# A change to a kernel

A Trainium2 kernel in Tile for eight cores. Each change is traced through the code before it is run; then its result is given, and at the end why.

## The inputs

From the reference program:

~~~python
kernel_name = 'mk_decoder_preln_d1_seqx_r8_758483'
~~~

The reference program's inputs, by name, type and shape, before any split over the cores:

~~~text
x: bfloat16 [16, 56, 128]
ctx_768: bfloat16 [16, 1500, 96]
L0_attn_W_qkv: bfloat16 [128, 384]
L0_attn_b_qkv: bfloat16 [384]
L0_attn_W_out: bfloat16 [128, 128]
L0_attn_b_out: bfloat16 [128]
L0_xattn_Wq: bfloat16 [128, 1024]
L0_xattn_Wkv: bfloat16 [96, 2048]
L0_xattn_Wproj: bfloat16 [1024, 128]
L0_xattn_bproj: bfloat16 [128]
L0_ffn_gate_w: bfloat16 [8, 128]
L0_ffn_ln_gamma: bfloat16 [128]
L0_ffn_ln_beta: bfloat16 [128]
L0_ffn_fc1s: bfloat16 [8, 512, 128]
L0_ffn_b1s: bfloat16 [8, 512]
L0_ffn_fc2s: bfloat16 [8, 128, 512]
L0_ffn_b2s: bfloat16 [8, 128]
~~~

## The kernel

This version passes the check below. Lines that stand in the diff are not repeated here, as marked.

~~~python
import numpy as np
import ml_dtypes
import concourse.bass as bass
from concourse import mybir
F32 = mybir.dt.float32
BF = mybir.dt.bfloat16
FH = mybir.dt.float16
ALU = mybir.AluOpType
ACTF = mybir.ActivationFunctionType
AX = mybir.AxisListType
ENG = mybir.EngineType
EPS = 1e-5
ALL = [list(range(8))]
TIE = 2.0 ** -37
def input_shard_spec():
    m = ("core_a", "core_b", "hbm")
    return {
        "x": (m, None, None),
        "ctx_768": (m, None, None),
        "L0_xattn_Wq": (None, m),
        "L0_xattn_Wproj": (m, None),
        "L0_ffn_fc1s": (m, None, None),
        "L0_ffn_fc2s": (m, None, None),
        "L0_ffn_b1s": (m, None),
    }
def _consts():
    p = np.arange(128)
    c = np.zeros((128, 24), np.float32)
    for j in range(4):
        c[:, j] = ((p // 8) % 4 == j)
    c[:, 4] = p < 127
    c[:, 5] = p == 127
    for e in range(8):
        c[:, 8 + e] = ((p < 24) & (p % 8 == e)) | (p == 56) | (p == 57)
        c[:, 16 + e] = -1.0 * ((p >= 32) & (p < 56) & ((p - 32) % 8 == e))
    t = np.arange(896)
    idx = np.stack([-(t // 128) * 128 * TIE, -(t % 128) * TIE]).astype(ml_dtypes.bfloat16)
    own = np.zeros((8, 2, 128), np.float32)
    for r in range(8):
        i = 112 * r + np.where(p < 64, np.minimum(p, 55), 56 + np.minimum(p - 64, 55))
        own[r, 0], own[r, 1] = (i // 128) * 128 * TIE, (i % 128) * TIE
    own = np.repeat(own[:, :, None, :], 8, axis=2).astype(ml_dtypes.bfloat16)
    eo = np.zeros((128, 2, 56), np.float16)
    for b in range(2):
        for s in range(56):
            eo[64 * b + s, s % 2, 28 * b + s // 2] = 1
    return c, idx, own, eo
def kernel(tc, ins, outs):
    nc = tc.nc
    V, S, G, T, SY = nc.vector, nc.scalar, nc.gpsimd, nc.tensor, nc.sync
    out = outs[0]
    ins = {k: v[tuple(slice(None) for _ in v.shape)] for k, v in ins.items()}
    cnp, inp, onp, enp = _consts()
    ctab = nc.inline_tensor(cnp, name="ctab")
    itab = nc.inline_tensor(inp, name="itab")
# ... lines 56 to 68 stand in the diff
            with tc.collective(replica_groups=ALL, shared_outs=[dst], sems=1) as cc:
                (rv,) = cc.sems
# ... lines 71 to 121 stand in the diff
            rs = t([128, 1], F32, tag + "rs")
            V.bn_stats(st[:], src)
# ... lines 124 to 167 stand in the diff
        T.transpose(pw[:, 1, 0:96], wk2[:], ident[0:96, 0:96])
        T.transpose(pw[:, 2, 0:96], wv2[:], ident[0:96, 0:96])
# ... lines 170 to 246 stand in the diff
        SY.dma_start(EO[:], etab[:, :])
        spa = t([64, 8, 112], BF, "spa")
        G.memset(spa[0:32], 0.0)
        G.memset(spa[32:64], 1.0)
        SY.dma_start(spa[56:58].rearrange("p r f -> p (r f)"), itab[:, :])
# ... lines 252 to 386 stand in the diff
        S.copy(x2T[:], pxt[:])
        st3 = t([128, 6], F32, "st3")
        mv3 = t([128, 2], F32, "mv3")
        V.bn_stats(st3[:], x2[:])
        V.bn_aggr(mv3[:], st3[:])
        ve3 = t([128, 2], F32, "ve3")
        V.tensor_scalar(ve3[:, 0:1], mv3[:, 1:2], EPS, None, op0=ALU.add)
        V.tensor_scalar(ve3[:, 1:2], mv3[:, 1:2], 1.0 + EPS, EPS * EPS, op0=ALU.mult, op1=ALU.add)
        rs3 = t([128, 2], F32, "rs3")
# ... lines 396 to 425 stand in the diff
        V.tensor_tensor(xu[:], x2[:], u[:], ALU.add)
# ... lines 427 to 492 stand in the diff
        SY.dma_start(ov, every[:])
~~~

## The check

Each version is built for the chip and then run in the instruction-level simulator with its race detector on. The run must end, and the outputs must be finite and agree with the reference within bounds. A version can fail by a data race, a semaphore race, a deadlock, NaN or inf, wrong values, a read of memory that it has not written, or a refusal by the build. The simulator fills memory that was never written with NaN and refuses most reads of bytes that still belong to an earlier tile. Tile gives a tile its slot at its first write; tiles of one tag take their slots in the order in which the code first writes them, while other ready work may be reordered; a deadlock over slots is found when the kernel is built.

## Change 1, to the kernel above

~~~diff
--- before.py
+++ after.py
@@ -56,13 +56,13 @@
     otab = nc.inline_tensor(onp, name="otab")
     etab = nc.inline_tensor(enp.reshape(128, 112), name="etab")
     with tc.sbuf_pool(name="sb", bufs=1) as sb, tc.psum_pool(name="ps", bufs=1) as ps, \
-            tc.manual_schedule(engines={ENG.PE, ENG.DVE, ENG.Activation, ENG.SP}):
+            tc.manual_schedule(engines={ENG.PE, ENG.DVE, ENG.Activation, ENG.SP, ENG.Pool}):
         def t(shape, dt, name, tag=None, bufs=None):
             return sb.tile(shape, dt, name=name, tag=tag or name, bufs=bufs or 1)
-        def psS(name, dt=F32, p=128):
-            return ps.tile([p, 2, 512], F32, name=name, tag="S", bufs=2)
-        def psO(name):
-            return ps.tile([128, 2, 512], F32, name=name, tag="O", bufs=1)
+        def psS(name, shape=(128, 2, 512), dt=F32):
+            return ps.tile(list(shape), dt, name=name, tag="S", bufs=2)
+        def psO(i, name, shape=(128, 512), dt=F32):
+            return ps.tile(list(shape), dt, name=name, tag=f"O{i}", bufs=1)
         def psM(shape, dt, name):
             return ps.tile(shape, dt, name=name, tag="M", bufs=2)
         def gather(dst, src):
@@ -71,51 +71,61 @@
                 cc.remote_dma_broadcast_einops(dst, src, remote_sem=rv, repeat="R p f -> S p R f")
                 cc.wait_inc(rv, 16, acquire=[dst])
         xs = t([128, 128], BF, "xs")
-        V.memset(xs[:], 0.0)
-        SY.dma_start(xs[0:56, :], ins["x"][0])
-        S.dma_start(xs[64:120, :], ins["x"][1])
+        xflat = ins["x"].rearrange("b s d -> (b s) d")
+        V.memset(xs[96:128, :], 0.0)
+        SY.dma_start(xs[0:64, :], xflat[0:64])
+        S.dma_start(xs[64:120, :], xflat[56:112])
+        cst = t([128, 24], F32, "cst")
+        SY.dma_start(cst[:], ctab[:, :])
         wqkv = t([128, 384], BF, "wqkv")
         S.dma_start(wqkv[:], ins["L0_attn_W_qkv"][:, :])
-        cst = t([128, 24], F32, "cst")
-        SY.dma_start(cst[:], ctab[:, :])
         wq2 = t([128, 128], BF, "wq2")
         SY.dma_start(wq2[:], ins["L0_xattn_Wq"][:, :])
+        wp2 = t([128, 128], BF, "wp2")
+        SY.dma_start(wp2[:], ins["L0_xattn_Wproj"][:, :])
         S.preload_act_table(ACTF.Exp)
         ident = t([128, 128], BF, "ident")
         V.memset(ident[:], 1.0)
+        rows = t([3, 128], BF, "rows")
+        rowp = t([1, 256], BF, "rowp")
         G.affine_select(out=ident[:], in_=ident[:], pattern=[[-1, 128]], compare_op=ALU.is_equal, fill=0.0, base=0, channel_multiplier=1)
-        rowp = t([1, 640], BF, "rowp")
-        G.dma_start(rowp[:, 0:384], ins["L0_attn_b_qkv"].unsqueeze(0))
+        G.dma_start(rows[:], ins["L0_attn_b_qkv"].rearrange("(a b) -> a b", a=3))
+        y1 = [t([125, 12, 97], BF, f"y{b}") for b in range(2)]
+        G.memset(y1[0][:, :, 96:97], 1.0)
+        P1 = t([128, 904], BF, "P1")
+        G.memset(P1[:, 896:904], 1.0)
         pid = G.partition_id()
         identh = t([128, 128], FH, "identh")
         mhalf = t([128, 1], F32, "mhalf")
         V.memset(mhalf[:], -0.5)
         ones1 = t([1, 128], BF, "ones1")
         V.memset(ones1[:], 1.0)
-        tm1 = t([1, 128], BF, "tm1")
-        V.memset(tm1[:], 1.0)
-        V.memset(tm1[:].rearrange("p (b s) -> p b s", b=2)[:, :, 56:64], 0.0)
         v9 = t([128, 16, 9], FH, "v9")
-        V.memset(v9[:, :, 8:9], 0.0)
+        V.memset(v9[:], 0.0)
         V.memset(v9[0:56, :, 8:9], 1.0)
         V.memset(v9[64:120, :, 8:9], 1.0)
+        oT = t([96, 2, 16, 64], FH, "oT")
+        V.memset(oT[:, :, :, 56:64], 0.0)
         V.tensor_copy(identh[:], ident[:])
-        wp2 = t([128, 128], BF, "wp2")
-        SY.dma_start(wp2[:], ins["L0_xattn_Wproj"][:, :])
         wout = t([128, 128], BF, "wout")
-        y1 = [t([125, 12, 97], BF, f"y{b}") for b in range(2)]
         ysrc = [ins["ctx_768"][b].rearrange("(p t) c -> p t c", t=12) for b in range(2)]
-        G.memset(y1[0][:, :, 96:97], 1.0)
-        SY.dma_start(wout[:], ins["L0_attn_W_out"][:, :])
         SY.dma_start(y1[0][0:112, :, 0:96], ysrc[0][0:112])
         SY.dma_start(y1[0][112:125, :, 0:96], ysrc[0][112:125])
+        SY.dma_start(wout[:], ins["L0_attn_W_out"][:, :])
         f1 = t([128, 4, 128], BF, "f1")
         SY.dma_start(f1[:], ins["L0_ffn_fc1s"][0].rearrange("(c p) d -> p c d", p=128))
         f2 = t([128, 512], BF, "f2")
         SY.dma_start(f2[:], ins["L0_ffn_fc2s"][0])
+        rows2 = t([2, 128], BF, "rows2")
+        SY.dma_start(rows2[0:1, :], ins["L0_ffn_ln_gamma"].unsqueeze(0))
+        SY.dma_start(rows2[1:2, :], ins["L0_ffn_ln_beta"].unsqueeze(0))
+        g8 = t([8, 128], BF, "g8")
+        SY.dma_start(g8[:], ins["L0_ffn_gate_w"][:, :])
+        b1r = t([1, 512], BF, "b1r")
+        SY.dma_start(b1r[:], ins["L0_ffn_b1s"])
         wk2 = t([96, 128], BF, "wk2")
         wv2 = t([96, 128], BF, "wv2")
-        def rstd_of(src, tag):
+        def norm(src, tag):
             st = t([128, 6], F32, tag + "st")
             mv = t([128, 2], F32, tag + "mv")
             ve = t([128, 1], F32, tag + "ve")
@@ -124,44 +134,50 @@
             V.bn_aggr(mv[:], st[:])
             V.tensor_scalar(ve[:], mv[:, 1:2], EPS, None, op0=ALU.add)
             G.tensor_tensor(rs[:], ve[:], mhalf[:], ALU.pow)
-            return mv, rs
-        def norm(src, tag):
-            mv, rs = rstd_of(src, tag)
             xn = t([128, 128], FH, tag + "xn")
             V.tensor_scalar(xn[:], src, mv[:, 0:1], rs[:], op0=ALU.subtract, op1=ALU.mult)
             return xn
         xn = norm(xs[:], "l1")
         G.dma_start(wk2[:], ins["L0_xattn_Wkv"][:, bass.ds(pid * 128, 128)])
         G.dma_start(wv2[:], ins["L0_xattn_Wkv"][:, bass.ds(pid * 128 + 1024, 128)])
-        G.dma_start(rowp[:, 384:512], ins["L0_attn_b_out"].unsqueeze(0))
+        G.dma_start(rowp[:, 0:128], ins["L0_attn_b_out"].unsqueeze(0))
+        G.dma_start(rowp[:, 128:256], ins["L0_xattn_bproj"].unsqueeze(0))
+        pr = psS("pr", (128, 3), BF)
+        T.transpose(pr[:], rows[:], ident[0:3, 0:3])
+        cols = t([128, 5], F32, "cols")
+        S.copy(cols[:, 0:3], pr[:])
+        cq = t([128, 1], F32, "cq")
+        S.activation(cq[:], cols[:, 0:1], ACTF.Copy, scale=cst[:, 3:4])
         pt = psM([128, 128], FH, "pt1")
         T.transpose(pt[:], xn[:], identh[:])
         xnT = t([128, 128], FH, "xnT")
         V.tensor_copy(xnT[:], pt[:])
-        pqk = psM([128, 2, 128], F32, "pqk")
-        for i in range(2):
-            T.matmul(pqk[:, i, :], lhsT=wqkv[:, 128 * i:128 * i + 128], rhs=xnT[:], start=True, stop=False)
-            T.matmul(pqk[:, i, :], lhsT=rowp[:, 128 * i:128 * i + 128], rhs=ones1[:], start=False, stop=True)
+        pq_ = psM([128, 128], F32, "pq_")
+        T.matmul(pq_[:], lhsT=wqkv[:, 0:128], rhs=xnT[:], start=True, stop=True)
+        pk_ = psO(0, "pk_", (128, 128))
+        T.matmul(pk_[:], lhsT=wqkv[:, 128:256], rhs=xnT[:], start=True, stop=True)
+        pq2 = psO(1, "pq2", (128, 128))
+        T.matmul(pq2[:], lhsT=wqkv[:, 0:128], rhs=xnT[:], start=True, stop=True)
         pv = psM([128, 128], F32, "pv")
-        T.matmul(pv[:], lhsT=xnT[:], rhs=wqkv[:, 256:384], start=True, stop=False)
-        T.matmul(pv[:], lhsT=tm1[:], rhs=rowp[:, 256:384], start=False, stop=True)
-        qm = t([128, 4, 128], FH, "qm")
+        T.matmul(pv[:], lhsT=xnT[:], rhs=wqkv[:, 256:384], start=True, stop=True)
+        qm = t([128, 3, 128], FH, "qm")
+        qm3 = t([128, 128], FH, "qm3")
         kT = t([128, 128], FH, "kT")
-        for j in range(3):
-            V.tensor_scalar(qm[:, j, :], pqk[:, 0, :], cst[:, j:j + 1], None, op0=ALU.mult)
-        S.activation(qm[:, 3, :], pqk[:, 0, :], ACTF.Copy, scale=cst[:, 3:4])
-        S.copy(kT[:], pqk[:, 1, :])
+        V.scalar_tensor_tensor(out=qm[:], in0=pq_[:].unsqueeze(1).to_broadcast([128, 3, 128]), scalar=cols[:, 0:1],
+                               in1=cst[:, 0:3].unsqueeze(2).to_broadcast([128, 3, 128]), op0=ALU.add, op1=ALU.mult)
+        S.activation(kT[:], pk_[:], ACTF.Identity, bias=cols[:, 1:2])
+        S.activation(qm3[:], pq2[:], ACTF.Identity, scale=cst[:, 3:4], bias=cq[:])
         V.tensor_copy(v9[:, :, 0:8], pv[:].rearrange("p (h d) -> p h d", d=8))
-        P1 = t([128, 904], BF, "P1")
-        G.memset(P1[:, 896:904], 1.0)
         for half in range(2):
             s1 = psS(f"s1{half}")
             for g2 in range(2):
                 g = half * 2 + g2
+                gr = slice(32 * g, 32 * g + 32)
                 for b in range(2):
-                    T.matmul(s1[64 * b:64 * b + 64, g2, 0:224].rearrange("p (j q) -> p j q", j=4),
-                             lhsT=kT[32 * g:32 * g + 32, 64 * b:64 * b + 64],
-                             rhs=qm[32 * g:32 * g + 32, :, 64 * b:64 * b + 56], start=True, stop=True)
+                    T.matmul(s1[64 * b:64 * b + 64, g2, 0:168].rearrange("p (j q) -> p j q", j=3),
+                             lhsT=kT[gr, 64 * b:64 * b + 64], rhs=qm[gr, :, 64 * b:64 * b + 56], start=True, stop=True)
+                    T.matmul(s1[64 * b:64 * b + 64, g2, 168:224],
+                             lhsT=kT[gr, 64 * b:64 * b + 64], rhs=qm3[gr, 64 * b:64 * b + 56], start=True, stop=True)
             S.activation(P1[:, half * 448:half * 448 + 448].rearrange("p (g c) -> p g c", g=2), s1[:, :, 0:224], ACTF.Exp)
         pw = psM([128, 3, 128], BF, "pw")
         T.transpose(pw[:, 0, :], wq2[:], ident[:])
@@ -170,77 +186,95 @@
         wT = t([128, 3, 128], BF, "wT")
         V.tensor_copy(wT[:, 0, :], pw[:, 0, :])
         V.tensor_copy(wT[:, 1:3, 0:96], pw[:, 1:3, 0:96])
-        pam = psO("pam")
+        pam = [psO(i, f"pam{i}") for i in range(2)]
+        aw = t([128, 2, 96], FH, "aw")
+        mw = t([96, 2, 128], FH, "mw")
         for i in range(2):
             r = slice(64 * i, 64 * i + 64)
-            T.matmul(pam[:, i, 0:96], lhsT=wT[r, 0, :], rhs=wT[r, 1, 0:96], start=True, stop=True)
+            T.matmul(pam[i][:, 0:96], lhsT=wT[r, 0, :], rhs=wT[r, 1, 0:96], start=True, stop=True)
         for i in range(2):
             r = slice(64 * i, 64 * i + 64)
-            T.matmul(pam[0:96, i, 128:256], lhsT=wT[r, 2, 0:96], rhs=wp2[r, :], start=True, stop=True)
-        aw = t([128, 2, 96], FH, "aw")
-        V.tensor_copy(aw[:], pam[:, :, 0:96])
-        mw = t([96, 2, 128], FH, "mw")
-        S.copy(mw[:], pam[0:96, :, 128:256])
+            T.matmul(pam[i][0:96, 128:256], lhsT=wT[r, 2, 0:96], rhs=wp2[r, :], start=True, stop=True)
+        V.tensor_copy(aw[:, 0, :], pam[0][:, 0:96])
+        V.tensor_copy(aw[:, 1, :], pam[1][:, 0:96])
+        S.copy(mw[:, 0, :], pam[0][0:96, 128:256])
+        S.copy(mw[:, 1, :], pam[1][0:96, 128:256])
+        awa = t([128, 8, 192], FH, "awa")
+        mwa = t([96, 8, 256], FH, "mwa")
+        gather(awa[:], aw[:].rearrange("p a c -> p (a c)"))
+        gather(mwa[:], mw[:].rearrange("p a c -> p (a c)"))
+        G.memset(y1[1][:, :, 95:97], 1.0)
+        SY.dma_start(y1[1][0:112, :, 0:96], ysrc[1][0:112])
+        SY.dma_start(y1[1][112:125, :, 0:96], ysrc[1][112:125])
         o1 = psM([128, 16, 9], F32, "o1")
         for h in range(16):
             for b in range(2):
                 T.matmul(o1[64 * b:64 * b + 64, h, :], lhsT=P1[64 * b:64 * b + 64, h * 56:h * 56 + 64],
                          rhs=v9[64 * b:64 * b + 64, h, :], start=True, stop=True)
-        awa = t([128, 8, 192], FH, "awa")
-        mwa = t([96, 8, 256], FH, "mwa")
-        gather(awa[:], aw[:].rearrange("p a c -> p (a c)"))
+        yT = [t([96, 12, 128], BF, f"yT{b}") for b in range(2)]
+        def ytrans(b, eng):
+            py = psS(f"py{b}", (96, 2, 8, 128), BF)
+            for k in range(12):
+                T.transpose(py[:, k // 6, k % 6, 0:125], y1[b][:, k, 0:96], ident[0:125, 0:125])
+            (eng.copy if eng is S else eng.tensor_copy)(yT[b][:, :, 0:125].rearrange("p (a k) c -> p a k c", a=2), py[:, :, 0:6, 0:125])
+        ytrans(0, S)
         rc1 = t([128, 16], F32, "rc1")
         V.reciprocal(rc1[:], o1[:, :, 8])
-        V.tensor_scalar(rc1[:], rc1[:], float(1.0 / np.sqrt(128.0)), None, op0=ALU.mult)
         on1 = t([128, 16, 8], FH, "on1")
         V.tensor_tensor(on1[:], o1[:, :, 0:8], rc1[:].unsqueeze(2).to_broadcast([128, 16, 8]), ALU.mult)
         pa = psM([128, 128], FH, "pa")
         T.transpose(pa[:], on1[:].rearrange("p h d -> p (h d)"), identh[:])
         aT = t([128, 128], FH, "aT")
-        V.tensor_copy(aT[:], pa[:])
+        V.tensor_scalar(aT[:], pa[:], cols[:, 2:3], float(1.0 / np.sqrt(128.0)), op0=ALU.add, op1=ALU.mult)
         po = psM([128, 128], F32, "po")
-        T.matmul(po[:], lhsT=ones1[:], rhs=rowp[:, 384:512], start=True, stop=False)
+        T.matmul(po[:], lhsT=ones1[:], rhs=rowp[:, 0:128], start=True, stop=False)
         T.matmul(po[:], lhsT=aT[:], rhs=wout[:], start=False, stop=True)
         x1 = t([128, 128], F32, "x1")
         V.tensor_tensor(x1[:], po[:], xs[:], ALU.add)
-        yT = [t([96, 12, 128], BF, f"yT{b}") for b in range(2)]
-        def ytrans(b, lo, hi):
-            py = psM([96, 8, 128], BF, f"py{b}{lo}")
-            for k in range(lo, hi):
-                T.transpose(py[:, k - lo, 0:125], y1[b][:, k, 0:96], ident[0:125, 0:125])
-            return py
-        def ycopy(eng, b, lo, hi, py):
-            (eng.copy if eng is S else eng.tensor_copy)(yT[b][:, lo:hi, 0:125], py[:, 0:hi - lo, 0:125])
+        C1 = t([128, 128], FH, "C1")
+        G.affine_select(out=C1[:], in_=ident[:], pattern=[[0, 128]], compare_op=ALU.not_equal, fill=-1.0, base=-127, channel_multiplier=1)
+        identf = t([128, 128], F32, "identf")
+        G.tensor_copy(identf[:], ident[:])
+        e127 = t([1, 128], BF, "e127")
+        G.memset(e127[:], 0.0)
+        G.memset(e127[:, 127:128], 1.0)
         xn2 = norm(x1[:], "l2")
-        py0 = ytrans(0, 0, 4)
-        ycopy(S, 0, 0, 4, py0)
+        LW = t([128, 128], FH, "LW")
+        fT = t([128, 1024], FH, "fT")
+        fraw = t([128, 512], BF, "fraw")
+        fw = t([128, 8, 1024], FH, "fw")
+        pf = psS("pf", (128, 2, 1024), BF)
+        for c in range(4):
+            T.transpose(pf[:, 0, 128 * c:128 * c + 128], f1[:, c, :], ident[:])
+        for c in range(4):
+            T.transpose(pf[:, 1, 128 * c:128 * c + 128], f2[:, 128 * c:128 * c + 128], ident[:])
+        S.copy(fraw[:], pf[:, 0, 0:512])
+        S.copy(fT[:, 512:1024], pf[:, 1, 0:512])
+        pr2 = psO(0, "pr2", (128, 2), BF)
+        T.transpose(pr2[:], rows2[:], ident[0:2, 0:2])
+        S.copy(cols[:, 3:5], pr2[:])
+        gm = t([8, 1], F32, "gm")
+        gc = t([8, 128], F32, "gc")
+        gT = t([128, 8], F32, "gT")
         pt2 = psM([128, 128], FH, "pt2")
         T.transpose(pt2[:], xn2[:], identh[:])
         xn2T = t([128, 128], FH, "xn2T")
         V.tensor_copy(xn2T[:], pt2[:])
-        qT = t([96, 2, 896], FH, "qT")
-        pq = [psS("pq0"), psO("pq1")]
+        ytrans(1, S)
+        qT = [[t([96, 448], FH, f"qT{b}{i}") for i in range(2)] for b in range(2)]
         for b in range(2):
-            for h in range(16):
-                T.matmul(pq[b][0:96, h // 8, (h % 8) * 56:(h % 8) * 56 + 56], lhsT=awa[:, h // 2, 96 * (h % 2):96 * (h % 2) + 96],
-                         rhs=xn2T[:, 64 * b:64 * b + 56], start=True, stop=True)
-            if b == 0:
-                V.tensor_copy(qT[:, 0, 0:448], pq[0][0:96, 0, 0:448])
-                S.copy(qT[:, 0, 448:896], pq[0][0:96, 1, 0:448])
-        V.tensor_copy(qT[:, 1, 0:448], pq[1][0:96, 0, 0:448])
-        V.tensor_copy(qT[:, 1, 448:896], pq[1][0:96, 1, 0:448])
-        gather(mwa[:], mw[:].rearrange("p a c -> p (a c)"))
-        G.memset(y1[1][:, :, 95:97], 1.0)
-        SY.dma_start(y1[1][0:112, :, 0:96], ysrc[1][0:112])
-        SY.dma_start(y1[1][112:125, :, 0:96], ysrc[1][112:125])
-        G.dma_start(rowp[:, 512:640], ins["L0_xattn_bproj"].unsqueeze(0))
-        rows2 = t([2, 128], BF, "rows2")
-        SY.dma_start(rows2[0:1, :], ins["L0_ffn_ln_gamma"].unsqueeze(0))
-        SY.dma_start(rows2[1:2, :], ins["L0_ffn_ln_beta"].unsqueeze(0))
-        b1r = t([1, 512], BF, "b1r")
-        SY.dma_start(b1r[:], ins["L0_ffn_b1s"])
-        g8 = t([8, 128], BF, "g8")
-        SY.dma_start(g8[:], ins["L0_ffn_gate_w"][:, :])
+            for i in range(2):
+                pq = psM([96, 448], F32, f"pq{b}{i}") if b == 0 else psO(i, f"pq{b}{i}", (96, 448))
+                for k in range(8):
+                    h = 8 * i + k
+                    T.matmul(pq[:, k * 56:k * 56 + 56], lhsT=awa[:, h // 2, 96 * (h % 2):96 * (h % 2) + 96],
+                             rhs=xn2T[:, 64 * b:64 * b + 56], start=True, stop=True)
+                if b == 0 and i == 1:
+                    S.copy(qT[b][i][:], pq[:])
+                else:
+                    V.tensor_copy(qT[b][i][:], pq[:])
+        V.tensor_scalar(LW[:], C1[:], cols[:, 3:4], None, op0=ALU.mult)
+        V.tensor_copy(LW[:, 127:128], cols[:, 4:5])
         b2r = t([1, 1024], BF, "b2r")
         SY.dma_start(b2r[:], ins["L0_ffn_b2s"].rearrange("e d -> (e d)").unsqueeze(0))
         EO = t([128, 112], FH, "EO")
@@ -252,135 +286,82 @@
         sel = t([64, 8, 128], BF, "sel")
         G.tensor_copy(sel[:], cst[0:64, 8:16].unsqueeze(2).to_broadcast([64, 8, 128]))
         G.dma_start(sel[58:60].rearrange("p a b -> p (a b)"), otab[bass.ds(pid, 1)].rearrange("r i e f -> (r i) (e f)"))
-        identf = t([128, 128], F32, "identf")
-        G.tensor_copy(identf[:], ident[:])
         EF = t([128, 112], F32, "EF")
         G.tensor_copy(EF[:], EO[:])
-        e127 = t([1, 128], BF, "e127")
-        G.memset(e127[:], 0.0)
-        G.memset(e127[:, 127:128], 1.0)
-        C1 = t([128, 128], FH, "C1")
-        G.affine_select(out=C1[:], in_=ident[:], pattern=[[0, 128]], compare_op=ALU.not_equal, fill=-1.0, base=-127, channel_multiplier=1)
-        LW = t([128, 128], FH, "LW")
-        gm = t([8, 1], F32, "gm")
-        gc = t([8, 128], F32, "gc")
-        gT = t([128, 8], F32, "gT")
-        cols = t([128, 2], F32, "cols")
-        fT = t([128, 1024], FH, "fT")
-        fraw = t([128, 512], BF, "fraw")
-        fw = t([128, 8, 1024], FH, "fw")
-        hs = [t([128, 2, 8, 64], FH, f"hs{i}") for i in range(2)]
-        for i in range(2):
+        hs = [t([128, 4, 2, 64], FH, f"hs{i}") for i in range(3)]
+        for i in range(3):
             G.memset(hs[i][:, :, :, 56:64], 0.0)
         def side(i):
-            if i == 0:
-                py = ytrans(0, 4, 12)
-                ycopy(V, 0, 4, 12, py)
-            elif i == 3:
-                pr = psM([128, 2], BF, "pr")
-                T.transpose(pr[:], rows2[:], ident[0:2, 0:2])
-                V.tensor_copy(cols[:], pr[:])
-                V.tensor_scalar(LW[:], C1[:], cols[:, 0:1], None, op0=ALU.mult)
-                V.tensor_copy(LW[:, 127:128], cols[:, 1:2])
-                pf = psM([128, 512], BF, "pf1")
-                for c in range(4):
-                    T.transpose(pf[:, 128 * c:128 * c + 128], f1[:, c, :], ident[:])
-                V.tensor_copy(fraw[:], pf[:])
-            elif i == 4:
-                pf = psM([128, 512], BF, "pf2")
-                for c in range(4):
-                    T.transpose(pf[:, 128 * c:128 * c + 128], f2[:, 128 * c:128 * c + 128], ident[:])
-                V.tensor_copy(fT[:, 512:1024], pf[:])
-            elif i == 5:
-                pf = psM([128, 512], F32, "pf3")
-                T.matmul(pf[:], lhsT=LW[:], rhs=fraw[:], start=True, stop=False)
-                T.matmul(pf[:], lhsT=e127[:], rhs=b1r[:], start=False, stop=True)
-                V.tensor_copy(fT[:, 0:512], pf[:])
+            if i == 3:
+                pf3 = psM([128, 512], F32, "pf3")
+                T.matmul(pf3[:], lhsT=LW[:], rhs=fraw[:], start=True, stop=False)
+                T.matmul(pf3[:], lhsT=e127[:], rhs=b1r[:], start=False, stop=True)
+                V.tensor_copy(fT[:, 0:512], pf3[:])
                 gather(fw[:], fT[:])
-            elif i == 7:
-                py = ytrans(1, 0, 8)
-                ycopy(V, 1, 0, 8, py)
-            elif i == 8:
-                py = ytrans(1, 8, 12)
-                ycopy(V, 1, 8, 12, py)
-            elif i == 9:
                 V.reduce_sum(gm[:], g8[:], axis=AX.X)
                 V.tensor_scalar(gm[:], gm[:], 1.0 / 128.0, None, op0=ALU.mult)
                 V.tensor_scalar(gc[:], g8[:], gm[:], None, op0=ALU.subtract)
+            elif i == 6:
                 pgc = psM([128, 8], F32, "pgc")
                 T.transpose(pgc[:], gc[:], identf[0:8, 0:8])
                 V.tensor_copy(gT[:], pgc[:])
-        x2 = t([128, 128], F32, "x2")
         on = [t([128, 7, 96], FH, f"on{b}") for b in range(2)]
-        oT = [t([96, 904], FH, f"oT{b}") for b in range(2)]
-        rc = [t([128, 7], F32, f"rc{b}") for b in range(2)]
+        rc = [[t([128, 4 - i], F32, f"rc{b}{i}") for i in range(2)] for b in range(2)]
         oo = {}
         Ps = {}
         def smm(b, k):
             s2 = psS(f"s2{b}_{k}")
             for i in range(2):
-                T.matmul(s2[0:125, i, 0:448], lhsT=yT[b][:, k, 0:125], rhs=qT[:, b, 448 * i:448 * i + 448], start=True, stop=True)
-            P = t([125, 896], BF, f"P{b}_{k}", tag="P", bufs=5)
+                T.matmul(s2[0:125, i, 0:448], lhsT=yT[b][:, k, 0:125], rhs=qT[b][i][:], start=True, stop=True)
+            P = t([125, 896], BF, f"P{b}_{k}", tag="P", bufs=6)
             S.activation(P[:].rearrange("p (a c) -> p a c", a=2), s2[0:125, :, 0:448], ACTF.Exp, scale=0.125)
             Ps[b, k] = P
         def pvmm(b, k):
             if k == 0:
-                oo[b] = psO(f"oo{b}")
+                oo[b] = [psO(i, f"oo{b}{i}") for i in range(2)]
             P = Ps.pop((b, k))
             for j in range(7):
                 bank, col = (0, j) if j < 4 else (1, j - 4)
-                T.matmul(oo[b][:, bank, col * 97:col * 97 + 97], lhsT=P[:, 128 * j:128 * j + 128], rhs=y1[b][:, k, :],
+                T.matmul(oo[b][bank][:, col * 97:col * 97 + 97], lhsT=P[:, 128 * j:128 * j + 128], rhs=y1[b][:, k, :],
                          start=(k == 0 and j in (0, 4)), stop=(k == 11), skip_group_check=True)
         def normalize(b):
-            o3 = [oo[b][:, bank, 0:97 * n].rearrange("p (j c) -> p j c", c=97) for bank, n in ((0, 4), (1, 3))]
-            V.reciprocal(rc[b][:, 0:4], o3[0][:, :, 96])
-            V.reciprocal(rc[b][:, 4:7], o3[1][:, :, 96])
-            V.tensor_tensor(on[b][:, 0:4, :], o3[0][:, :, 0:96], rc[b][:, 0:4].unsqueeze(2).to_broadcast([128, 4, 96]), ALU.mult)
-            if b == 0:
-                V.tensor_tensor(on[b][:, 4:7, :], o3[1][:, :, 0:96], rc[b][:, 4:7].unsqueeze(2).to_broadcast([128, 3, 96]), ALU.mult)
-            else:
-                for j in range(3):
-                    S.activation(on[b][:, 4 + j, :], o3[1][:, j, 0:96], ACTF.Copy, scale=rc[b][:, 4 + j:5 + j])
-        def otrans(b):
-            pot = psM([96, 896], FH, f"pot{b}")
-            for j in range(7):
-                T.transpose(pot[:, 128 * j:128 * j + 128], on[b][:, j, :], identh[:])
-            if b == 0:
-                V.tensor_copy(oT[b][:, 0:896], pot[:])
-            else:
-                V.tensor_copy(oT[b][:, 0:512], pot[:, 0:512])
-                S.copy(oT[b][:, 512:896], pot[:, 512:896])
-        def project(b):
-            px = psM([128, 128], F32, f"px{b}")
-            rr = slice(64 * b, 64 * b + 64)
-            T.matmul(px[rr, :], lhsT=ones1[:, 0:64], rhs=rowp[:, 512:640], start=True, stop=False)
-            for h in range(16):
-                T.matmul(px[rr, :], lhsT=oT[b][:, h * 56:h * 56 + 64], rhs=mwa[:, h // 2, 128 * (h % 2):128 * (h % 2) + 128],
-                         start=False, stop=(h == 15))
-            V.tensor_tensor(x2[rr, :], px[rr, :], x1[rr, :], ALU.add)
-        for b in range(2):
-            G.memset(oT[b][:, 896:904], 0.0)
+            for i, lo, n in ((0, 0, 4), (1, 4, 3)):
+                o3 = oo[b][i][:, 0:97 * n].rearrange("p (j c) -> p j c", c=97)
+                V.reciprocal(rc[b][i][:], o3[:, :, 96])
+                V.tensor_tensor(on[b][:, lo:lo + n, :], o3[:, :, 0:96], rc[b][i][:].unsqueeze(2).to_broadcast([128, n, 96]), ALU.mult)
         pend = []
         for i in range(24):
             b, k = divmod(i, 12)
             smm(b, k)
             pend.append((b, k))
-            lag = 2 if i < 13 else 3
+            lag = 2 if i < 12 else 4
             while len(pend) > lag:
                 pvmm(*pend.pop(0))
-                if (b, k) and pend and pend[0] == (1, 0):
+                if pend[0] == (1, 0):
                     normalize(0)
             side(i)
-            if i == 16:
-                otrans(0)
-            if i == 18:
-                project(0)
         for bk in pend:
             pvmm(*bk)
         S.preload_act_table(ACTF.Gelu_apprx_tanh)
+        pot0 = psM([96, 896], FH, "pot0")
+        for j in range(7):
+            T.transpose(pot0[:, 128 * j:128 * j + 128], on[0][:, j, :], identh[:])
+        S.copy(oT[:, 0, :, 0:56], pot0[:].rearrange("p (h s) -> p h s", s=56))
         normalize(1)
-        otrans(1)
-        project(1)
+        pota = psM([96, 512], FH, "pota")
+        for j in range(4):
+            T.transpose(pota[:, 128 * j:128 * j + 128], on[1][:, j, :], identh[:])
+        V.tensor_copy(oT[:, 1, 0:9, 0:56], pota[:, 0:504].rearrange("p (h s) -> p h s", s=56))
+        potb = psS("potb", (96, 512), FH)
+        for j in range(3, 7):
+            T.transpose(potb[:, 128 * j - 384:128 * j - 256], on[1][:, j, :], identh[:])
+        S.copy(oT[:, 1, 9:16, 0:56], potb[:, 120:512].rearrange("p (h s) -> p h s", s=56))
+        px = psM([128, 128], F32, "px")
+        T.matmul(px[:], lhsT=ones1[:], rhs=rowp[:, 128:256], start=True, stop=False)
+        for h in range(16):
+            T.matmul(px[:], lhsT=oT[:, :, h, :], rhs=mwa[:, h // 2, 128 * (h % 2):128 * (h % 2) + 128], start=False, stop=(h == 15))
+        x2 = t([128, 128], F32, "x2")
+        V.tensor_tensor(x2[:], px[:], x1[:], ALU.add)
         pxt = psM([128, 128], F32, "pxt")
         T.transpose(pxt[:], x2[:], identf[:])
         x2T = t([128, 128], F32, "x2T")
@@ -396,30 +377,31 @@
         G.tensor_tensor(rs3[:], ve3[:], mhalf[:].to_broadcast([128, 2]), ALU.pow)
         pg = psM([128, 8], F32, "pg")
         T.matmul(pg[:], lhsT=x2T[:], rhs=gT[:], start=True, stop=True)
-        oe = psO("oe")
+        oe = [psO(i, f"oe{i}") for i in range(2)]
         for i in range(2):
-            T.matmul(oe[:, i, :], lhsT=ones1[:], rhs=b2r[:, 512 * i:512 * i + 512], start=True, stop=False, skip_group_check=True)
+            T.matmul(oe[i][:], lhsT=ones1[:], rhs=b2r[:, 512 * i:512 * i + 512], start=True, stop=False, skip_group_check=True)
         v3 = t([128, 3, 8], F32, "v3")
         th = t([128, 8], F32, "th")
         S.activation(th[:], pg[:], ACTF.Tanh, scale=rs3[:, 0:1])
         z = t([128, 128], FH, "z")
         V.tensor_scalar(z[:], x2[:], mv3[:, 0:1], rs3[:, 1:2], op0=ALU.subtract, op1=ALU.mult)
+        pz = psM([128, 128], FH, "pz")
+        T.transpose(pz[:], z[:], identh[:])
+        zT = t([128, 128], FH, "zT")
+        S.activation(zT[:], pz[:], ACTF.Identity, scale=cst[:, 4:5], bias=cst[:, 5:6])
         V.tensor_scalar(v3[:, 0, :], th[:], 1.0, 0.5, op0=ALU.add, op1=ALU.mult)
         vb = v3[:].rearrange("p a e -> p (a e)").bitcast(BF).rearrange("p (n two) -> p n two", two=2)[:, :, 1]
         V.tensor_tensor(v3[:, 1, :], v3[:, 0, :], vb[:, 0:8], ALU.subtract)
         V.tensor_tensor(v3[:, 2, :], v3[:, 1, :], vb[:, 8:16], ALU.subtract)
-        pz = psM([128, 128], FH, "pz")
-        T.transpose(pz[:], z[:], identh[:])
-        zT = t([128, 128], FH, "zT")
-        S.activation(zT[:], pz[:], ACTF.Identity, scale=cst[:, 4:5], bias=cst[:, 5:6])
         psp = psM([64, 128], BF, "psp")
         T.transpose(psp[0:24, :], vb, ident[:])
         T.transpose(psp[32:56, :], vb, ident[:])
-        spT = t([24, 112], BF, "spT")
-        V.tensor_copy(spT[:].rearrange("p (b s) -> p b s", b=2), psp[0:24, :].rearrange("p (b s) -> p b s", b=2)[:, :, 0:56])
-        gather(spa[0:24], spT[:])
-        V.tensor_tensor(sel[32:56], psp[32:56, :].unsqueeze(1).to_broadcast([24, 8, 128]),
-                        cst[32:56, 16:24].unsqueeze(2).to_broadcast([24, 8, 128]), ALU.mult)
+        spT = t([64, 128], BF, "spT")
+        V.tensor_copy(spT[0:24, 0:112].rearrange("p (b s) -> p b s", b=2), psp[0:24, :].rearrange("p (b s) -> p b s", b=2)[:, :, 0:56])
+        gather(spa[0:24], spT[0:24, 0:112])
+        V.tensor_copy(spT[32:56, :], psp[32:56, :])
+        for e in range(8):
+            V.tensor_scalar(sel[32:56, e, :], spT[32:56, :], cst[32:56, 16 + e:17 + e], None, op0=ALU.mult)
         u = t([128, 128], F32, "u")
         xu = t([128, 128], F32, "xu")
         V.tensor_scalar(u[:], x2[:], mv3[:, 0:1], rs3[:, 0:1], op0=ALU.subtract, op1=ALU.mult)
@@ -427,66 +409,91 @@
         Ev = t([128, 8, 112], FH, "Ev")
         for e in range(8):
             G.tensor_scalar(Ev[:, e, :], EO[:], v3[:, 0, e:e + 1], None, op0=ALU.mult)
-        oes = t([128, 8, 128], FH, "oes")
+        oes = [t([128, 4, 128], FH, f"oes{i}") for i in range(2)]
         zv = zT[:].rearrange("p (b s) -> p b s", b=2)[:, :, 0:56]
-        def fc1(p):
-            ph = psS(f"ph{p}")
-            for e2 in range(2):
-                for c in range(4):
-                    T.matmul(ph[:, e2, 112 * c:112 * c + 112].rearrange("p (b s) -> p b s", b=2),
-                             lhsT=fw[:, 2 * p + e2, 128 * c:128 * c + 128], rhs=zv, start=True, stop=True)
-            S.activation(hs[p % 2][:, :, :, 0:56], ph[:, :, 0:448].rearrange("p a (c s) -> p a c s", s=56), ACTF.Gelu_apprx_tanh)
-        def fc2(p):
-            for e2 in range(2):
-                e = 2 * p + e2
-                hh = hs[p % 2][:, e2].rearrange("p (c b) s -> p c (b s)", b=2)
-                for c in range(4):
-                    T.matmul(oe[:, e // 4, (e % 4) * 128:(e % 4) * 128 + 128], lhsT=hh[:, c, :], rhs=fw[:, e, 512 + 128 * c:640 + 128 * c],
-                             start=False, stop=(c == 3), skip_group_check=True)
-        rank = t([128, 8], F32, "rank")
-        dw = t([128, 8, 112], FH, "dw")
+        def fc1(e):
+            ph = psM([128, 448], F32, f"ph{e}")
+            for c in range(4):
+                T.matmul(ph[:, 112 * c:112 * c + 112].rearrange("p (b s) -> p b s", b=2),
+                         lhsT=fw[:, e, 128 * c:128 * c + 128], rhs=zv, start=True, stop=True)
+            S.activation(hs[e % 3][:, :, :, 0:56], ph[:].rearrange("p (c b s) -> p c b s", b=2, s=56), ACTF.Gelu_apprx_tanh)
+        def fc2(e):
+            for c in range(4):
+                T.matmul(oe[e // 4][:, (e % 4) * 128:(e % 4) * 128 + 128], lhsT=hs[e % 3][:, c].rearrange("p b s -> p (b s)"),
+                         rhs=fw[:, e, 512 + 128 * c:640 + 128 * c], start=False, stop=(c == 3), skip_group_check=True)
+        rank = [t([128, 1], F32, f"rank{e}") for e in range(8)]
+        dw = [t([128, 112], FH, f"dw{e}") for e in range(8)]
+        acts = (4, 6)
+        dds = {}
         def dmm(e):
-            dd = psS(f"dd{e}")
+            dds[e] = psS(f"dd{e}")
             for i in range(2):
-                T.matmul(dd[:, i, 0:448], lhsT=sel[:, e, :], rhs=spa[:, 4 * i:4 * i + 4, :], start=True, stop=True)
-            return dd
-        def rk(e, dd, act):
-            jk = t([128, 2, 448], BF, f"jk{e}", tag="jka" if act else "jkv", bufs=2)
+                T.matmul(dds[e][:, i, 0:448], lhsT=sel[:, e, :], rhs=spa[:, 4 * i:4 * i + 4, :], start=True, stop=True)
+        def rk(e):
+            dd = dds.pop(e)
+            act = e in acts
+            jk = t([128, 2, 448], BF, f"jk{e}", tag="jka" if act else "jkv", bufs=1)
             if act:
-                S.activation(jk[:], dd[:, :, 0:448], ACTF.Sign, accum_out=rank[:, e:e + 1])
+                S.activation(jk[:], dd[:, :, 0:448], ACTF.Sign, accum_out=rank[e][:])
             else:
-                V.tensor_scalar(jk[:], dd[:, :, 0:448], 0.0, None, op0=ALU.is_gt, op1=ALU.add, accum_out=rank[:, e:e + 1])
-        def weigh(e, act):
-            V.scalar_tensor_tensor(out=dw[:, e, :], in0=rank[:, e:e + 1].to_broadcast([128, 112]), scalar=-672.0 if act else 111.5,
+                V.tensor_scalar(jk[:], dd[:, :, 0:448], 0.0, None, op0=ALU.is_gt, op1=ALU.add, accum_out=rank[e][:])
+        def weigh(e):
+            V.scalar_tensor_tensor(out=dw[e][:], in0=rank[e][:].to_broadcast([128, 112]), scalar=-672.0 if e in acts else 111.5,
                                    in1=Ev[:, e, :], op0=ALU.is_lt, op1=ALU.mult)
-        fc1(0)
-        fc1(1)
-        fc2(0)
-        fc1(2)
-        fc2(1)
-        fc1(3)
-        fc2(2)
-        V.tensor_copy(oes[:, 0:4, :], oe[:, 0, :].rearrange("p (e d) -> p e d", e=4))
-        fc2(3)
-        S.copy(oes[:, 4:8, :], oe[:, 1, :].rearrange("p (e d) -> p e d", e=4))
-        res = psM([56, 2, 128], F32, "res")
+        for e in range(5):
+            fc1(e)
+            if e >= 1:
+                fc2(e - 1)
+        dmm(0)
+        rk(0)
+        dmm(1)
+        rk(1)
+        V.tensor_copy(oes[0][:], oe[0][:].rearrange("p (e d) -> p e d", e=4))
+        fc1(5)
+        fc2(4)
+        fc1(6)
+        fc2(5)
+        dmm(2)
+        rk(2)
+        fc1(7)
+        fc2(6)
+        fc2(7)
+        S.copy(oes[1][:], oe[1][:].rearrange("p (e d) -> p e d", e=4))
+        weigh(0)
+        weigh(1)
+        dmm(3)
+        rk(3)
+        dmm(4)
+        rk(4)
+        res = [psM([56, 128], F32, f"res{i}") for i in range(2)]
         for i in range(2):
-            T.matmul(res[:, i, :], lhsT=EF[:, 56 * i:56 * i + 56], rhs=xu[:], start=(i == 0), stop=False, skip_group_check=True)
-        def comb(e, stop):
+            T.matmul(res[i][:], lhsT=EF[:, 56 * i:56 * i + 56], rhs=xu[:], start=True, stop=False, skip_group_check=True)
+        def comb(e, stop=False):
             for i in range(2):
-                T.matmul(res[:, i, :], lhsT=dw[:, e, 56 * i:56 * i + 56], rhs=oes[:, e, :], start=False, stop=stop, skip_group_check=True)
-        acts = (1, 3, 5)
-        for e in range(8):
-            dd = dmm(e)
-            rk(e, dd, e in acts)
-            if e >= 2:
-                comb(e - 2, False)
-            weigh(e, e in acts)
-        comb(6, False)
+                T.matmul(res[i][:], lhsT=dw[e][:, 56 * i:56 * i + 56], rhs=oes[e // 4][:, e % 4, :], start=False, stop=stop, skip_group_check=True)
+        comb(0)
+        comb(1)
+        weigh(2)
+        weigh(3)
+        dmm(5)
+        rk(5)
+        dmm(6)
+        rk(6)
+        comb(2)
+        comb(3)
+        weigh(4)
+        dmm(7)
+        rk(7)
+        weigh(5)
+        weigh(6)
+        comb(4)
+        comb(5)
+        comb(6)
+        weigh(7)
         comb(7, True)
         ro = t([56, 256], BF, "ro")
-        V.tensor_copy(ro[:, 0:128], res[:, 0, :])
-        S.copy(ro[:, 128:256], res[:, 1, :])
+        V.tensor_copy(ro[:, 0:128], res[0][:])
+        S.copy(ro[:, 128:256], res[1][:])
         every = t([56, 8, 256], BF, "every")
         gather(every[:], ro[:])
         ov = out.rearrange("(r b) s e -> r (b s e)", r=8).rearrange("r (p f) -> p r f", f=256)
~~~

### Trace

1. Hunks in diff order:
 - Pool joins the manual schedule; `psS` takes a shape; tag `O` splits into `O0`/`O1`.
 - `xs` loads through `xflat`; `tm1` is removed; `v9` memset is widened; `rows`, `rows2`, `g8`, `b1r` load early; `oT` is one tile.
 - `norm` is merged; biases become columns `cols`, `cq`; q, k, v matmuls lose their bias rows; `qm3` is split off.
 - `pam` gets two tiles; both gathers move up; `ytrans` uses tag `S`; FFN transposes move up; `qT` is split in four.
 - Attention loop: lag 4, `P` bufs 6; normalisation, output transposes and projection move to the end.
 - Router: `spT` grows to 64 rows. FFN goes per expert with three `hs`; ranks, `dw`, `oes`, `res` are split and interleaved.

2. PSUM space. `S` is 2 × 4096 B = 4 banks, `O0` and `O1` one each, `M` two: 8 banks. `pf` (2×1024 BF) and `py` (2×8×128 BF) are 4096 B each and fit an `S` slot. `pam[0]` and `pam[1]` take different row tiles (partitions 0 and 64) into different banks, which suits the Trainium skill's PSUM page on row tiles sharing a bank. The `s1` row groups g2=0,1 also sit in separate banks.

3. Slot cycle over tag `M`? `pv` needs pt1 freed by the `xnT` copy; `pw` needs pq_ freed by the `qm` instruction; `o1` needs pv freed by the `v9` copy. Each evacuation stands earlier on its engine. `O0`: pk_, pam0, pr2, pq10, oo00, oo10, oe0; each has a reader before the next write. No cycle.

4. Does `normalize(0)` precede `oo[1]`? At i=11 two entries remain. i=12 gives 3, i=13 gives 4, i=14 pops (0,10), i=15 pops (0,11) and leaves (1,0) first, so `normalize(0)` runs. i=16 pops (1,0), which allocates `oo[1]`. The `P` tiles alive peak at 5 of 6. `pend[0]` never indexes an empty list, as the lag is at least 2. Closed.

5. Now the `xs` rows. Old: all zero, rows 0:56 from batch 0, rows 64:120 from batch 1. New: `V.memset(xs[96:128, :], 0.0)`, `xs[0:64] <- xflat[0:64]`, `xs[64:120] <- xflat[56:112]`. Every row is written: 0–63, 64–119, and 120–127 by memset. The overlap at rows 96–119 is a write after write that Tile orders. But rows 56–63 now hold flat rows 56–63, that is tokens 0–7 of batch 1, not zero. Does anything downstream cancel them?

6. Trace those rows. `xn` rows 56–63 are normal layer-normed tokens; `xnT` columns 56–63 are non-zero. `T.matmul(pv[:], lhsT=xnT[:], rhs=wqkv[:, 256:384], start=True, stop=True)` gives non-zero V in partitions 56–63. `V.memset(v9[:], 0.0)` zeroes v9, but afterwards `V.tensor_copy(v9[:, :, 0:8], pv[:].rearrange(...))` writes all 128 partitions, so the zero in rows 56–63 survives only in column 8.

7. Are the P1 rows masked? `s1` is formed with `lhsT=kT[gr, 64 * b:64 * b + 64]`, all 64 keys, and the Exp covers every partition; P1 rows 56–63 are positive. `o1` has `lhsT=P1[64 * b:64 * b + 64, ...]` and `rhs=v9[64 * b:64 * b + 64, h, :]`, contracting over 64 rows. For b=0 the numerator sums 64 keys, the denominator in column 8 only 56, because `v9[0:56, :, 8:9]` alone is 1. For b=1 the pads 120–127 are zero rows: xn = 0, V = 0, and no bias is added now, so batch 1 is right. The old version had V zero in both pad ranges, through zero xs and the masked `tm1` bias. So every query of batch 0 receives eight foreign values. Nothing printed removes them.

8. Size of that error: eight extra keys next to 56, with weights exp(q·k). `aT` is `(pa + b_v)/sqrt(128)`, so the error is divided by about 11.3 before `wout` and the residual. It then enters `x1`, the cross attention, the gate and the top-112 rank comparison, where a changed score can swap whole expert contributions. The weight scale and the bound are not printed, so the visible size stays uncertain; the formula itself is wrong.

9. Bias algebra otherwise. `qm = (pq_+bq)·mask` and `qm3 = pq2·mask3 + bq·mask3` with `cq`; both match. `kT` adds column 1. The V bias is added after normalisation, right when weights sum to 1. `cols[:, 0:3]` is written by `S.copy` before its users; `cols[:, 3:5]` before `LW`. The `qm` instruction has one PSUM tensor only, legal on VectorE.

10. Output of cross attention. `pota[:, 0:504]` is 9 heads × 56; `potb` starts at column 384 and 504−384 = 120, with 392 = 7×56 for heads 9–15. `oT[:, :, h, :]` is 2×64 = 128 columns, pads 56:64 zeroed by VectorE. Correct.

11. FFN. `hs[e % 3]`: fc1(3) overwrites slot 0 after fc2(0), already issued on TensorE; fc1(7) uses slot 1 after fc2(4). fc2 reads 2×64 columns with pads memset by `G.memset`. `oes[0]` is copied after fc2(3), `oes[1]` after fc2(7). `dd` tiles alternate two `S` slots: dmm(2) waits on rk(0), issued earlier on VectorE.

12. Router. `spT[32:56]` is copied before the eight `sel[32:56, e, :]` writes, with `cst` starting in the same quadrant. `acts=(4,6)` is used consistently in `rk` and `weigh`. `rank[e]` precedes `weigh(e)`, which precedes `comb(e)`. No fault.

13. Pool in order: the gathers' inputs come from earlier work on other engines, and no Pool instruction stands before its own producer. No hang is visible.

14. Weighing: synchronisation, space and slots close. The one fault found is step 7, on every schedule: batch-0 self attention adds V of eight foreign tokens to the numerator. Values stay finite. Forecast: a mismatch with the reference, unless the 1/sqrt(128) factor keeps it within the bound.

Verdict before the run: it gives wrong values (chance of passing: 32 in 100).

### Result

The version was refused by the build.

~~~text
AssertionError: matmul: the stationary operand (lhsT) lowers to [[2048, 96], [1024, 2], [1, 64]], which must be a [K, M] pattern with exactly one free dimension (got 3 dims including the partition dim); slice or rearrange lhsT so its free dims merge (the compiler back end: "RHS AP can only have one free dimension")
~~~

## Trying a fix

The message refuses an lhsT of [[2048, 96], [1024, 2], [1, 64]]. Those are the numbers of `oT[:, :, h, :]` in the `px` matmul: `oT` is `[96, 2, 16, 64]`, so a row is 2048 elements and the batches stand 16 × 64 = 1024 apart. The 64 slots of one batch do not meet the next, so the two free dims cannot merge. The change's joint `oT` tile set this off; step 10 counted only 128 columns. A repair must place both batches of a head side by side: `[96, 16, 2, 64]`, with the three writes following. The printed `hs` operand already merges. Step 7 names a second fault, values in `v9` rows 56–63; copying only the valid rows cures it and keeps the new `xs` loads.

~~~diff
--- before.py
+++ after.py
@@ -105,5 +105,5 @@
         V.memset(v9[0:56, :, 8:9], 1.0)
         V.memset(v9[64:120, :, 8:9], 1.0)
-        oT = t([96, 2, 16, 64], FH, "oT")
+        oT = t([96, 16, 2, 64], FH, "oT")
         V.memset(oT[:, :, :, 56:64], 0.0)
         V.tensor_copy(identh[:], ident[:])
@@ -168,5 +168,6 @@
         S.activation(kT[:], pk_[:], ACTF.Identity, bias=cols[:, 1:2])
         S.activation(qm3[:], pq2[:], ACTF.Identity, scale=cst[:, 3:4], bias=cq[:])
-        V.tensor_copy(v9[:, :, 0:8], pv[:].rearrange("p (h d) -> p h d", d=8))
+        V.tensor_copy(v9[0:56, :, 0:8], pv[0:56, :].rearrange("p (h d) -> p h d", d=8))
+        V.tensor_copy(v9[64:120, :, 0:8], pv[64:120, :].rearrange("p (h d) -> p h d", d=8))
         for half in range(2):
             s1 = psS(f"s1{half}")
@@ -347,18 +348,18 @@
         for j in range(7):
             T.transpose(pot0[:, 128 * j:128 * j + 128], on[0][:, j, :], identh[:])
-        S.copy(oT[:, 0, :, 0:56], pot0[:].rearrange("p (h s) -> p h s", s=56))
+        S.copy(oT[:, :, 0, 0:56], pot0[:].rearrange("p (h s) -> p h s", s=56))
         normalize(1)
         pota = psM([96, 512], FH, "pota")
         for j in range(4):
             T.transpose(pota[:, 128 * j:128 * j + 128], on[1][:, j, :], identh[:])
-        V.tensor_copy(oT[:, 1, 0:9, 0:56], pota[:, 0:504].rearrange("p (h s) -> p h s", s=56))
+        V.tensor_copy(oT[:, 0:9, 1, 0:56], pota[:, 0:504].rearrange("p (h s) -> p h s", s=56))
         potb = psS("potb", (96, 512), FH)
         for j in range(3, 7):
             T.transpose(potb[:, 128 * j - 384:128 * j - 256], on[1][:, j, :], identh[:])
-        S.copy(oT[:, 1, 9:16, 0:56], potb[:, 120:512].rearrange("p (h s) -> p h s", s=56))
+        S.copy(oT[:, 9:16, 1, 0:56], potb[:, 120:512].rearrange("p (h s) -> p h s", s=56))
         px = psM([128, 128], F32, "px")
         T.matmul(px[:], lhsT=ones1[:], rhs=rowp[:, 128:256], start=True, stop=False)
         for h in range(16):
-            T.matmul(px[:], lhsT=oT[:, :, h, :], rhs=mwa[:, h // 2, 128 * (h % 2):128 * (h % 2) + 128], start=False, stop=(h == 15))
+            T.matmul(px[:], lhsT=oT[:, h].rearrange("p b s -> p (b s)"), rhs=mwa[:, h // 2, 128 * (h % 2):128 * (h % 2) + 128], start=False, stop=(h == 15))
         x2 = t([128, 128], F32, "x2")
         V.tensor_tensor(x2[:], px[:], x1[:], ALU.add)
~~~

Each `px` operand becomes one run of 128 elements, batch 0 in columns 0–63 and batch 1 in 64–127, with the memset of slots 56–63 unchanged. The tile keeps its size. The split copy leaves the zeros of `v9` in the pad rows, so the eight foreign tokens drop out of the numerator. The remaining risk is a further refusal or a race that the build error hid, as the change touches many places at once. Chance of passing: 77 in 100.

The patched version passed the check.

The run confirms that the build accepts the new `oT` operand and that the outputs agree within bounds; the patched version was not run on a chip. The patch cures the operand and keeps the joint tile. Both mends ran together, so the split `v9` copy is not proven alone: no run shows whether step 7's error would have exceeded the bound. Zeroing `xs` rows 56–63 would be another place. The side-by-side layout is not the only repair, though the try says that a repair must have it: a matmul per batch and head with `oT[:, b, h, :]` into that batch's 64 rows of `px`, as `project` did before the change, would also give an lhsT with one free dimension.

## Why change 1 failed

The rule comes from the message and holds outside the DoubleRow modes: a stationary operand must be a [K, M] pattern with exactly one free dimension, so two free dims are accepted only if they merge: here the outer step has to equal the inner count times the inner step. Before the change one tile per batch protected the operand, since `oT[b][:, h * 56:h * 56 + 64]` is a single contiguous slice.

For step 7's fault the rule is that a pad key must be zero in the numerator as well as in the column of ones. Zero `xs` rows and the masked `tm1` bias gave that before.

On a chip. The build refuses this version, so no program exists and nothing reaches a chip.

The trace in hindsight. Step 10 went wrong: "`oT[:, :, h, :]` is 2×64 = 128 columns, pads 56:64 zeroed by VectorE. Correct." It counted elements and did not work out the steps. The change's own `fc2` showed the contrast: its lhsT comes from a tile laid out `[128, 4, 2, 64]`, where the two dims are adjacent.

Step 1 is also wrong where it says that normalisation moves to the end: `normalize(0)` stays in the loop and runs at i=15, as step 4 finds. This plays no part in the refusal.

Steps 5 to 7 hold as a second fault, which the patched version removes. Step 14 named it as the only fault and forecast a mismatch from it, although the build refuses the operand of step 10 before any value is computed.

Step 4's peak of 5 `P` tiles is correct: pending holds 5 at most before a pop.

To carry over. When a matmul's lhsT is a view with more than one free dim, for instance after per-batch tiles are merged into one, write out the step and count of every free dim and check that they merge into one.
